# A change to a kernel

A Trainium2 kernel in raw Bass. Each change is traced through the code before it is run; then its result is given, and at the end why.

## The inputs

From the reference program:

~~~python
kernel_name = 'mk_conv_preact_d1_conv_nchw64_3bdc3f'
_drawn_inputs = setup_inputs
def setup_inputs(seed: int = 0):
    np.random.seed(seed)
    _w = jnp.asarray
    def _rec_inputs():
        import jax
        import jax.numpy as jnp
        _gk = jax.random.key(seed)
        x = -7.791e-05 + 0.5477 * jax.random.normal(jax.random.fold_in(_gk, 1), (16, 64, 256, 256), jnp.float32)
        return x
    x = _rec_inputs()
    def _L0_conv_setup():
        import jax, jax.numpy as jnp
        import numpy as np
        EPS = 0.001
        key = jax.random.key(seed)
        k1, k2 = jax.random.split(key)
        B, C, W, H = (16, 64, 256, 256)
        x = jax.random.normal(k1, (B, C, W, H), dtype=jnp.float32)
        keep = (jax.random.uniform(k2, (B, W, H)) < 0.3).astype(jnp.float32)
        x = x * keep[:, None, :, :]
        return {'x': x}
    _L0_conv_all = _L0_conv_setup()
    _L0_conv_in = {k: v for k, v in _L0_conv_all.items() if k in ()}
    del _L0_conv_all
    return {
        "x": x,
    }
def setup_inputs(seed=0):
    import zlib
    import numpy as np
    out = dict(_drawn_inputs(seed))
    spreads = {}
    factors = {}
    for name, (base, spread) in spreads.items():
        noise = np.random.default_rng([zlib.crc32(name.encode()), seed]).standard_normal(out[name].shape)
        drawn = base * np.exp(spread * noise) if base else spread * noise
        out[name] = jnp.asarray(drawn.astype(out[name].dtype))
    for name, factor in factors.items():
        out[name] = (out[name] * factor).astype(out[name].dtype)
    return out
~~~

## The kernel

This version passes the check below.

~~~python
from contextlib import ExitStack
import concourse.bass as bass
from concourse import mybir
ALU = mybir.AluOpType
ACT = mybir.ActivationFunctionType
F32 = mybir.dt.float32
BF16 = mybir.dt.bfloat16
I32 = mybir.dt.int32
AX_X = mybir.AxisListType.X
P = 128
GROUPS = 32
GN_EPS = 1e-5
BN_EPS = 1e-3
RING = 8
SPARE = 2
SUB_BLOCKS = 2
G_BUFS = 4
def norm_conv_kernel(nc: bass.Bass, x: bass.AP, out: bass.AP):
    B, C, W, H = x.shape
    HALVES = P // C
    N = W * H // HALVES
    BLOCKS = P // HALVES
    BLK = N // BLOCKS
    CHUNK = N // RING
    SUB = SUB_BLOCKS * BLK
    CHUNK_BLOCKS = CHUNK // BLK
    CHUNK_SUBS = CHUNK // SUB
    IMAGE_SUBS = N // SUB
    HALF_SUBS = IMAGE_SUBS // 2
    GROUP_P = P // GROUPS
    TILES = B * IMAGE_SUBS
    CONSTS = 9
    STORES = [B] * (RING - SPARE) + [B - 1] * SPARE + [1] * SPARE
    STATS = 6
    assert P % C == 0 and IMAGE_SUBS % G_BUFS == 0 and BLK <= 512 and CHUNK_SUBS * RING == IMAGE_SUBS and B >= 4
    x_rows = x.rearrange("b c w h -> b (c w h)").rearrange("b (p n) -> b p n", p=P)
    out_rows = out.rearrange("b c w h -> b (c w h)").rearrange("b (p n) -> b p n", p=P)
    ctx = ExitStack()
    with ctx:
        def sb(name, shape, dt=F32):
            return ctx.enter_context(nc.sbuf_tensor(name, shape, dt))
        def psum(name, shape):
            return ctx.enter_context(nc.psum_tensor(name, shape, F32))
        def sem(name):
            return ctx.enter_context(nc.semaphore(name))
        slots = sb("slots", [P, RING + SPARE, CHUNK])
        g = sb("g", [P, G_BUFS, SUB])
        nonzero = sb("nonzero", [P, B, BLK], BF16)
        stats = sb("stats", [P, RING, CHUNK_BLOCKS * STATS])
        mean_var = sb("mean_var", [P, 2])
        ch_stats = sb("ch_stats", [P, 2, B])
        ch_mean = ch_stats[:, 0, :]
        ch_var = ch_stats[:, 1, :]
        group_mean = sb("group_mean", [P, B])
        group_rstd = sb("group_rstd", [P, B])
        dev = sb("dev", [P, B])
        work_a = sb("work_a", [P, B])
        work_b = sb("work_b", [P, B])
        group_var = sb("group_var", [P, B])
        group_std = sb("group_std", [P, B])
        col = sb("col", [P, 8])
        bn_mean, bn_sum, n_max, bn_var, bn_std, bn_w, bn_inv, inv_total = (col[:, i:i + 1] for i in range(8))
        n_part = sb("n_part", [P, B])
        carrier = sb("carrier", [P, 1])[:, :]
        n_row = sb("n_row", [P, 1])[:, :]
        left_out = sb("left_out", [1, 1], I32)
        parity = sb("parity", [P, HALVES, C])
        band = sb("band", [P, 2 * P])
        group_avg = sb("group_avg", [P, P])
        chan_avg = sb("chan_avg", [P, P])
        ones = sb("ones", [P, P])
        first_x = sb("first_x", [P, B])
        first_g = sb("first_g", [P, B])
        first_m = sb("first_m", [P, B])
        first_out = sb("first_out", [P, B])
        pad = sb("pad", [P, B])
        has_pad = sb("has_pad", [P, B])
        tile_sums = sb("tile_sums", [P, 2])
        tile_acc = sb("tile_acc", [P, 1])[:, :]
        tile_x = slots[:, 0, 0:SUB]
        tile_y = slots[:, 1, 0:SUB]
        tile_c = slots[:, 2, 0:SUB]
        SPREAD_SLOT = 4
        spread = slots[:, SPREAD_SLOT, :].bitcast(BF16)[:, 0:BLOCKS * P] if CHUNK * 2 >= BLOCKS * P else \
            sb("spread", [P, BLOCKS * P], BF16)[:, :]
        pos_sum = [psum(f"pos_sum{i}", [P, BLK]) for i in range(2)]
        small_ps = psum("small_ps", [P, B])
        mask_ps = psum("mask_ps", [P, SUB_BLOCKS, 512])
        consts_ready = sem("consts_ready")
        band_ready = sem("band_ready")
        aggregated = sem("aggregated")
        kept = sem("kept")
        loaded = [sem(f"loaded{s}") for s in range(RING + SPARE)]
        stored = [sem(f"stored{s}") for s in range(RING + SPARE)]
        chunk_summed = sem("chunk_summed")
        dve_step = sem("dve_step")
        small_in = sem("small_in")
        small_out = sem("small_out")
        sqrt_in = sem("sqrt_in")
        sqrt_out = sem("sqrt_out")
        g_ready = sem("g_ready")
        g_summed = sem("g_summed")
        out_ready = sem("out_ready")
        mask_done = sem("mask_done")
        flag_ready = sem("flag_ready")
        spread_ready = sem("spread_ready")
        first_loaded = sem("first_loaded")
        first_mask = sem("first_mask")
        first_done = sem("first_done")
        first_stored = sem("first_stored")
        tile_loaded = sem("tile_loaded")
        tile_mask = sem("tile_mask")
        tile_step = sem("tile_step")
        tile_used = sem("tile_used")
        tile_out = sem("tile_out")
        tile_stored = sem("tile_stored")
        def column_slot(o_is_first, o_is_second, c):
            if o_is_first:
                return c
            if o_is_second:
                return RING + c if c < SPARE else c - SPARE
            return (c - SPARE) % RING
        def columns(c):
            return slice(c * CHUNK, (c + 1) * CHUNK)
        def load(sp, b, c, s):
            sp.dma_start(slots[:, s, :], x_rows[b, :, columns(c)]).then_inc(loaded[s], 16)
        block = ctx.enter_context(nc.Block())
        @block.sync
        def _(sp):
            for c in range(RING):
                load(sp, 0, c, c)
            with sp.Fori(1, B) as b:
                for c in range(RING):
                    sp.wait_ge(chunk_summed, b * RING + (c + 1 - RING))
                    load(sp, b, c, c)
            for c in range(RING):
                s = column_slot(False, True, c)
                if c >= SPARE:
                    sp.wait_ge(stored[s], 16)
                load(sp, 0, c, s)
            with sp.Fori(1, B - 1) as b:
                for c in range(RING):
                    s = column_slot(False, False, c)
                    sp.wait_ge(stored[s], b * 16 + (16 if c >= SPARE else 0))
                    load(sp, b, c, s)
            for s in range(RING + SPARE):
                sp.wait_ge(stored[s], STORES[s] * 16)
            sp.wait_ge(flag_ready, 1)
            any_left_out = sp.value_load(left_out[0:1, 0:1], min_val=0, max_val=B * W * H)
            with sp.If(any_left_out > 0):
                with nc.allow_non_contiguous_dma("the first position of every channel"):
                    sp.dma_start(first_x[:, :], x_rows.rearrange("b p n -> p b n")[:, :, 0]).then_inc(first_loaded, 16)
                for sweep in range(2):
                    with sp.Fori(0, B) as b:
                        with sp.Fori(0, IMAGE_SUBS) as t:
                            sp.wait_ge(tile_used, b * IMAGE_SUBS + t + (sweep * TILES + 1))
                            sp.dma_start(tile_x, x_rows[b, :, bass.ds(t * SUB, SUB)]).then_inc(tile_loaded, 16)
                sp.sem_inc(tile_stored, 16)
                with sp.Fori(0, B) as b:
                    with sp.Fori(0, IMAGE_SUBS) as t:
                        sp.wait_ge(tile_used, b * IMAGE_SUBS + t + (2 * TILES + 1))
                        sp.dma_start(tile_x, x_rows[b, :, bass.ds(t * SUB, SUB)]).then_inc(tile_loaded, 16)
                        sp.wait_ge(tile_out, b * IMAGE_SUBS + t + 1)
                        sp.dma_start(out_rows[b, :, bass.ds(t * SUB, SUB)], tile_y).then_inc(tile_stored, 16)
                sp.wait_ge(tile_stored, (TILES + 1) * 16)
                sp.wait_ge(first_done, 1)
                with nc.allow_non_contiguous_dma("the first position of every channel"):
                    sp.dma_start(out_rows.rearrange("b p n -> p b n")[0:P:HALVES, :, 0],
                                 first_out[0:P:HALVES, :]).then_inc(first_stored, 16)
                sp.wait_ge(first_stored, 16)
            sp.nop()
        @block.gpsimd
        def _(pool):
            pool.memset(ones[:, :], 1.0).then_inc(consts_ready, 1)
            pool.memset(parity[:, :, :], 1.0).then_inc(consts_ready, 1)
            pool.memset(group_avg[:, :], 1.0 / GROUP_P).then_inc(consts_ready, 1)
            pool.memset(chan_avg[:, :], 1.0 / (HALVES * B)).then_inc(consts_ready, 1)
            pool.wait_ge(consts_ready, 4)
            pool.affine_select(out=parity[:, :, :], in_=parity[:, :, :], compare_op=ALU.is_equal, fill=0.0, base=0,
                               pattern=[[-1, HALVES], [-HALVES, C]], channel_multiplier=1).then_inc(consts_ready, 1)
            def keep_blocks(t, width, step):
                v = t.rearrange("p (i j) -> p i j", j=width)
                pool.affine_select(out=v, in_=v, compare_op=ALU.is_ge, fill=0.0, base=0,
                                   pattern=[[-width, v.shape[1]], [0, width]],
                                   channel_multiplier=step).then_inc(consts_ready, 1)
            def keep_blocks_end(t, width, step):
                v = t.rearrange("p (i j) -> p i j", j=width)
                pool.affine_select(out=v, in_=v, compare_op=ALU.is_ge, fill=0.0, base=width - step,
                                   pattern=[[width, v.shape[1]], [0, width]],
                                   channel_multiplier=-step).then_inc(consts_ready, 1)
            keep_blocks(group_avg[:, :], GROUP_P, 1)
            keep_blocks(chan_avg[:, :], HALVES, 1)
            pool.wait_ge(consts_ready, 7)
            keep_blocks_end(group_avg[:, :], GROUP_P, 1)
            keep_blocks_end(chan_avg[:, :], HALVES, 1)
            pool.wait_ge(flag_ready, 1)
            any_left_out = pool.value_load(left_out[0:1, 0:1], min_val=0, max_val=B * W * H)
            with pool.If(any_left_out > 0):
                pool.wait_ge(stored[SPREAD_SLOT], STORES[SPREAD_SLOT] * 16)
                v = spread.rearrange("q (k c h) -> q k c h", c=C, h=HALVES)
                pool.memset(spread, 1.0).then_inc(spread_ready, 1)
                pool.wait_ge(spread_ready, 1)
                pool.affine_select(out=v, in_=v, compare_op=ALU.is_equal, fill=0.0, base=0,
                                   pattern=[[-HALVES, BLOCKS], [0, C], [-1, HALVES]],
                                   channel_multiplier=1).then_inc(spread_ready, 1)
            pool.nop()
        @block.scalar
        def _(act):
            for n in range(2):
                act.wait_ge(sqrt_in, n + 1)
                nc.scalar.activation(*((group_std[:, :], group_var[:, :]), (bn_std, bn_var))[n],
                                     ACT.Sqrt).then_inc(sqrt_out, 1)
            def store(b, o, c, s):
                act.wait_ge(out_ready, o * IMAGE_SUBS + (c + 1) * CHUNK_SUBS)
                act.dma_start(out_rows[b, :, columns(c)], slots[:, s, :]).then_inc(stored[s], 16)
            for c in range(RING):
                store(B - 1, 0, c, column_slot(True, False, c))
            for c in range(RING):
                store(0, 1, c, column_slot(False, True, c))
            with act.Fori(1, B - 1) as b:
                for c in range(RING):
                    store(b, b + 1, c, column_slot(False, False, c))
            act.wait_ge(flag_ready, 1)
            any_left_out = act.value_load(left_out[0:1, 0:1], min_val=0, max_val=B * W * H)
            with act.If(any_left_out > 0):
                act.wait_ge(sqrt_in, 3)
                nc.scalar.activation(bn_std, bn_var, ACT.Sqrt).then_inc(sqrt_out, 1)
            act.nop()
        @block.tensor
        def _(pe):
            def small(n, lhsT, rhs, width):
                pe.wait_ge(small_in, n)
                nc.tensor.matmul(small_ps[:, 0:width], lhsT, rhs, start=True, stop=True).then_inc(small_out, 1)
            pe.wait_ge(consts_ready, CONSTS)
            small(1, group_avg[:, :], ch_mean, B)
            small(2, group_avg[:, :], work_b[:, :], B)
            small(3, chan_avg[:, :], bn_sum, 1)
            small(4, chan_avg[:, :], bn_sum, 1)
            def sum_image(o, first):
                for s in range(IMAGE_SUBS):
                    half = s // HALF_SUBS
                    if s % HALF_SUBS == 0 and not first:
                        pe.wait_ge(mask_done, o * 2 + (half - 1))
                    pe.wait_ge(g_ready, o * IMAGE_SUBS + (s + 1))
                    for j in range(SUB_BLOCKS):
                        k = s * SUB_BLOCKS + j
                        last = nc.tensor.matmul(pos_sum[half][:, :], band[:, P - HALVES * k:2 * P - HALVES * k],
                                                g[:, s % G_BUFS, j * BLK:(j + 1) * BLK],
                                                start=(s % HALF_SUBS == 0 and j == 0),
                                                stop=(s % HALF_SUBS == HALF_SUBS - 1 and j == SUB_BLOCKS - 1))
                    last.then_inc(g_summed, 1)
            pe.wait_ge(band_ready, 2)
            sum_image(0, True)
            with pe.Fori(1, B) as o:
                sum_image(o, False)
            small(5, ones[:, :], n_row, 1)
            pe.wait_ge(flag_ready, 1)
            any_left_out = pe.value_load(left_out[0:1, 0:1], min_val=0, max_val=B * W * H)
            with pe.If(any_left_out > 0):
                pe.wait_ge(spread_ready, 2)
                nc.tensor.matmul(mask_ps[:, 0, 0:B], spread[:, 0:P], nonzero[:, :, 0],
                                 start=True, stop=True).then_inc(first_mask, 1)
                small(6, ones[:, :], n_part[:, :], B)
                for sweep in range(3):
                    with pe.Fori(0, B) as b:
                        with pe.Fori(0, IMAGE_SUBS) as t:
                            pe.wait_ge(tile_used, b * IMAGE_SUBS + t + (sweep * TILES + 1))
                            for j in range(SUB_BLOCKS):
                                last = nc.tensor.matmul(mask_ps[:, j, 0:BLK],
                                                        spread[:, bass.ds(t * (SUB_BLOCKS * P) + j * P, P)],
                                                        nonzero[:, b, :], start=True, stop=True)
                            last.then_inc(tile_mask, 1)
                    if sweep < 2:
                        small(7 + sweep, chan_avg[:, :], bn_sum, 1)
            pe.nop()
        def general_vector(dve, link, small, rsqrt):
            even = band[:, P:P + 1]
            dve.wait_ge(first_mask, 1)
            link(nc.vector.tensor_copy(first_m[:, :], mask_ps[:, 0, 0:B]))
            small(6)
            link(nc.vector.tensor_reduce(n_max, small_ps[:, :], AX_X, ALU.max))
            link(nc.vector.tensor_scalar(pad[:, :], small_ps[:, :], -1.0, n_max, ALU.mult, ALU.add))
            link(nc.vector.tensor_scalar(has_pad[:, :], pad[:, :], 0.0, None, ALU.is_gt))
            link(nc.vector.tensor_scalar(pad[:, :], pad[:, :], even, None, ALU.mult))
            link(nc.vector.tensor_scalar(inv_total, n_max, float(B), 1.0, ALU.mult, ALU.max))
            link(nc.vector.reciprocal(inv_total, inv_total))
            dve.wait_ge(first_loaded, 16)
            link(nc.vector.tensor_tensor(first_g[:, :], first_x[:, :], group_mean[:, :], ALU.subtract))
            link(nc.vector.tensor_tensor(first_g[:, :], first_g[:, :], group_rstd[:, :], ALU.mult))
            ops = [0]
            def sweep(n, tile_steps, done):
                with dve.Fori(0, B) as b:
                    with dve.Fori(0, IMAGE_SUBS) as t:
                        i = dve.snap(b * IMAGE_SUBS + t)
                        dve.wait_ge(tile_loaded, i * 16 + (n * TILES + 1) * 16)
                        dve.wait_ge(tile_mask, i + (n * TILES + 1))
                        if n == 2:
                            dve.wait_ge(tile_stored, (i + 1) * 16)
                        todo = tile_steps(b)
                        for k, step in enumerate(todo):
                            step().then_inc(tile_step, 1)
                            dve.wait_ge(tile_step, i * len(todo) + (ops[0] + k + 1))
                        for s in done:
                            dve.sem_inc(s, 1)
                ops[0] += TILES * len(todo)
            x_t = tile_x.rearrange("p (k j) -> p k j", k=SUB_BLOCKS)
            a_t, b_t, c_t, y_t = (v.rearrange("p (k j) -> p k j", k=SUB_BLOCKS)
                                  for v in (g[:, 0, :], g[:, 1, :], tile_c, tile_y))
            m_t = mask_ps[:, :, 0:BLK]
            V = nc.vector
            def g_of(b):
                return lambda: V.tensor_scalar(a_t, x_t, group_mean[:, bass.ds(b, 1)], group_rstd[:, bass.ds(b, 1)],
                                               ALU.subtract, ALU.mult)
            link(V.memset(tile_sums[:, :], 0.0))
            dve.sem_inc(tile_used, 1)
            sweep(0, lambda b: [
                g_of(b),
                lambda: V.scalar_tensor_tensor(out=b_t, in0=a_t, scalar=1.0, in1=m_t, op0=ALU.mult, op1=ALU.mult,
                                               accum_out=tile_acc),
                lambda: V.tensor_tensor(tile_sums[:, 0:1], tile_sums[:, 0:1], tile_acc, ALU.add),
            ], [tile_used])
            link(V.tensor_tensor(work_a[:, :], pad[:, :], first_g[:, :], ALU.mult))
            link(V.tensor_reduce(bn_w, work_a[:, :], AX_X, ALU.add))
            link(V.tensor_tensor(bn_sum, bn_w, tile_sums[:, 0:1], ALU.add))
            small(7)
            link(V.tensor_scalar(bn_mean, small_ps[:, 0:1], float(HALVES * B), inv_total, ALU.mult, ALU.mult))
            sweep(1, lambda b: [
                g_of(b),
                lambda: V.tensor_scalar(b_t, a_t, bn_mean, None, ALU.subtract),
                lambda: V.tensor_tensor(a_t, b_t, m_t, ALU.mult),
                lambda: V.scalar_tensor_tensor(out=b_t, in0=a_t, scalar=1.0, in1=a_t, op0=ALU.mult, op1=ALU.mult,
                                               accum_out=tile_acc),
                lambda: V.tensor_tensor(tile_sums[:, 1:2], tile_sums[:, 1:2], tile_acc, ALU.add),
            ], [tile_used])
            link(V.tensor_scalar(work_a[:, :], first_g[:, :], bn_mean, None, ALU.subtract))
            link(V.tensor_tensor(work_a[:, :], work_a[:, :], work_a[:, :], ALU.mult))
            link(V.tensor_tensor(work_a[:, :], work_a[:, :], pad[:, :], ALU.mult))
            link(V.tensor_reduce(bn_w, work_a[:, :], AX_X, ALU.add))
            link(V.tensor_tensor(bn_sum, bn_w, tile_sums[:, 1:2], ALU.add))
            small(8)
            link(V.tensor_scalar(bn_var, small_ps[:, 0:1], float(HALVES * B), inv_total, ALU.mult, ALU.mult))
            link(V.tensor_scalar(bn_var, bn_var, BN_EPS, None, ALU.add))
            rsqrt(3, bn_inv, bn_var, bn_std, bn_w)
            link(V.tensor_tensor(first_m[:, :], first_m[:, :], has_pad[:, :], ALU.max))
            link(V.tensor_scalar(work_a[:, :], first_m[:, :], -1.0, 1.0, ALU.mult, ALU.add))
            link(V.scalar_tensor_tensor(out=work_a[:, :], in0=first_m[:, :], scalar=bn_inv, in1=work_a[:, :],
                                        op0=ALU.mult, op1=ALU.add))
            link(V.tensor_tensor(first_g[:, :], first_g[:, :], work_a[:, :], ALU.mult))
            V.tensor_tensor(first_out[:, :], first_g[:, :], first_x[:, :], ALU.add).then_inc(first_done, 1)
            sweep(2, lambda b: [
                g_of(b),
                lambda: V.tensor_scalar(b_t, m_t, -1.0, 1.0, ALU.mult, ALU.add),
                lambda: V.scalar_tensor_tensor(out=c_t, in0=m_t, scalar=bn_inv, in1=b_t, op0=ALU.mult, op1=ALU.add),
                lambda: V.tensor_tensor(b_t, a_t, c_t, ALU.mult),
                lambda: V.tensor_tensor(y_t, b_t, x_t, ALU.add),
            ], [tile_used, tile_out])
        @block.vector
        def _(dve):
            steps = [0]
            def link(ins):
                steps[0] += 1
                ins.then_inc(dve_step, 1)
                dve.wait_ge(dve_step, steps[0])
            nc.vector.memset(band[:, :], 0.0).then_inc(band_ready, 1)
            dve.wait_ge(band_ready, 1)
            dve.wait_ge(consts_ready, CONSTS)
            nc.vector.tensor_reduce(band[:, P:P + HALVES], parity[:, :, :], AX_X, ALU.add).then_inc(band_ready, 1)
            with dve.Fori(0, B) as b:
                for c in range(RING):
                    dve.wait_ge(loaded[c], (b + 1) * 16)
                    for k in range(CHUNK_BLOCKS):
                        last = nc.vector.bn_stats(stats[:, c, k * STATS:(k + 1) * STATS],
                                                  slots[:, c, k * BLK:(k + 1) * BLK])
                    last.then_inc(chunk_summed, 1)
                dve.wait_ge(chunk_summed, (b + 1) * RING)
                nc.vector.memset(carrier, 0.0)
                nc.vector.bn_aggr(mean_var[:, :], stats.rearrange("p c s -> p (c s)")).then_inc(aggregated, 1)
                dve.wait_ge(aggregated, b + 1)
                nc.vector.tensor_copy(ch_stats[:, :, b], mean_var[:, :]).then_inc(kept, 1)
            dve.wait_ge(kept, B)
            def small(n):
                dve.sem_inc(small_in, 1)
                dve.wait_ge(small_out, n)
            def rsqrt(n, out_, var, std, t):
                dve.sem_inc(sqrt_in, 1)
                dve.wait_ge(sqrt_out, n)
                link(nc.vector.reciprocal(out_, std))
                link(nc.vector.tensor_tensor(t, out_, out_, ALU.mult))
                link(nc.vector.tensor_tensor(t, t, var, ALU.mult))
                link(nc.vector.tensor_scalar(t, t, -0.5, 1.5, ALU.mult, ALU.add))
                link(nc.vector.tensor_tensor(out_, out_, t, ALU.mult))
            small(1)
            link(nc.vector.tensor_copy(group_mean[:, :], small_ps[:, :]))
            link(nc.vector.tensor_tensor(dev[:, :], ch_mean, group_mean[:, :], ALU.subtract))
            link(nc.vector.tensor_tensor(work_a[:, :], dev[:, :], dev[:, :], ALU.mult))
            link(nc.vector.tensor_tensor(work_b[:, :], work_a[:, :], ch_var, ALU.add))
            small(2)
            link(nc.vector.tensor_scalar(group_var[:, :], small_ps[:, :], GN_EPS, None, ALU.add))
            rsqrt(1, group_rstd[:, :], group_var[:, :], group_std[:, :], work_a[:, :])
            link(nc.vector.tensor_tensor(dev[:, :], dev[:, :], group_rstd[:, :], ALU.mult))
            link(nc.vector.tensor_reduce(bn_sum, dev[:, :], AX_X, ALU.add))
            small(3)
            link(nc.vector.tensor_copy(bn_mean, small_ps[:, 0:1]))
            link(nc.vector.tensor_scalar(dev[:, :], dev[:, :], bn_mean, None, ALU.subtract))
            link(nc.vector.tensor_tensor(dev[:, :], dev[:, :], dev[:, :], ALU.mult))
            link(nc.vector.tensor_tensor(work_a[:, :], group_rstd[:, :], group_rstd[:, :], ALU.mult))
            link(nc.vector.tensor_tensor(work_a[:, :], work_a[:, :], ch_var, ALU.mult))
            link(nc.vector.tensor_tensor(work_a[:, :], work_a[:, :], dev[:, :], ALU.add))
            link(nc.vector.tensor_reduce(bn_sum, work_a[:, :], AX_X, ALU.add))
            small(4)
            link(nc.vector.tensor_scalar(bn_var, small_ps[:, 0:1], BN_EPS, None, ALU.add))
            rsqrt(2, bn_inv, bn_var, bn_std, bn_w)
            def normalise(b, o, s, slot, loads, first):
                if s % CHUNK_SUBS == 0:
                    dve.wait_ge(loaded[slot], loads * 16)
                if not first or s >= G_BUFS:
                    dve.wait_ge(g_summed, o * IMAGE_SUBS + (s + 1 - G_BUFS))
                    dve.wait_ge(out_ready, o * IMAGE_SUBS + (s + 1 - G_BUFS))
                nc.vector.tensor_scalar(g[:, s % G_BUFS, :], sub_tile(slot, s), group_mean[:, bass.ds(b, 1)],
                                        group_rstd[:, bass.ds(b, 1)], ALU.subtract, ALU.mult).then_inc(g_ready, 1)
            def add_residual(o, s, slot):
                dve.wait_ge(g_ready, o * IMAGE_SUBS + (s + 1))
                nc.vector.scalar_tensor_tensor(out=sub_tile(slot, s), in0=g[:, s % G_BUFS, :], scalar=bn_inv,
                                               in1=sub_tile(slot, s), op0=ALU.mult, op1=ALU.add).then_inc(out_ready, 1)
            def take_mask(b, o, half):
                dve.wait_ge(g_summed, o * IMAGE_SUBS + (half + 1) * HALF_SUBS)
                rows = slice(half * (P // 2), (half + 1) * (P // 2))
                nc.vector.tensor_scalar(nonzero[rows, b, :], pos_sum[half][rows, :], 0.0, 0.0, ALU.not_equal, ALU.add,
                                        accum_out=n_part[rows, bass.ds(b, 1)]).then_inc(mask_done, 1)
            def sub_tile(slot, s):
                h = s % CHUNK_SUBS
                return slots[:, slot, h * SUB:(h + 1) * SUB]
            def image(b, o, b_before, where, loads, slot_before):
                for s in range(IMAGE_SUBS):
                    c = s // CHUNK_SUBS
                    normalise(b, o, s, where(c), loads(c), b_before is None)
                    if s:
                        add_residual(o, s - 1, where((s - 1) // CHUNK_SUBS))
                    elif b_before is not None:
                        add_residual(o - 1, IMAGE_SUBS - 1, slot_before)
                    if s == 2 and b_before is not None:
                        take_mask(b_before, o - 1, 1)
                    if s == HALF_SUBS + 2:
                        take_mask(b, o, 0)
            image(B - 1, 0, None, lambda c: column_slot(True, False, c), lambda c: B, None)
            image(0, 1, B - 1, lambda c: column_slot(False, True, c),
                  lambda c: 1 if c < SPARE else B + 1, column_slot(True, False, RING - 1))
            assert column_slot(False, True, RING - 1) == column_slot(False, False, RING - 1)
            with dve.Fori(1, B - 1) as b:
                image(b, b + 1, b - 1, lambda c: column_slot(False, False, c),
                      lambda c: b + (B + 1 if c >= SPARE else B), column_slot(False, False, RING - 1))
            add_residual(B - 1, IMAGE_SUBS - 1, column_slot(False, False, RING - 1))
            take_mask(B - 2, B - 1, 1)
            dve.wait_ge(mask_done, 2 * B)
            link(nc.vector.tensor_reduce(n_row, n_part[:, :], AX_X, ALU.add))
            small(5)
            nc.vector.tensor_scalar(left_out[0:1, 0:1], small_ps[0:1, 0:1], -1.0, float(B * W * H),
                                    ALU.mult, ALU.add).then_inc(flag_ready, 1)
            dve.wait_ge(flag_ready, 1)
            any_left_out = dve.value_load(left_out[0:1, 0:1], min_val=0, max_val=B * W * H)
            with dve.If(any_left_out > 0):
                general_vector(dve, link, small, rsqrt)
            dve.nop()
def kernel(x):
    import numpy as _np
    import concourse.bacc as _bacc
    from concourse.bass_utils import run_bass_kernel_spmd as _run
    nc = _bacc.Bacc("TRN2", target_bir_lowering=False, num_devices=1)
    a = _np.ascontiguousarray(x)
    x_dram = nc.dram_tensor("in_x_dram", a.shape, mybir.dt.from_np(a.dtype), kind="ExternalInput").ap()
    out_dram = nc.dram_tensor("out_0_dram", a.shape, F32, kind="ExternalOutput").ap()
    norm_conv_kernel(nc, x_dram, out_dram)
    r = _run(nc, [{"in_x_dram": a}], core_ids=[0])
    return r.results[0]["out_0_dram"]
~~~

## The check

Each version is built for the chip and then run in the instruction-level simulator with its race detector on. The run must end, and the outputs must be finite and agree with the reference within bounds. A version can fail by a data race, a semaphore race, a deadlock, NaN or inf, wrong values, a read of memory that it has not written, or a refusal by the build. The simulator fills memory that was never written with NaN and refuses most reads of bytes that still belong to an earlier tile.

## Change 1, to the kernel above

~~~diff
--- before.py
+++ after.py
@@ -5,16 +5,19 @@
 ACT = mybir.ActivationFunctionType
 F32 = mybir.dt.float32
 BF16 = mybir.dt.bfloat16
+U8 = mybir.dt.uint8
 I32 = mybir.dt.int32
 AX_X = mybir.AxisListType.X
 P = 128
 GROUPS = 32
 GN_EPS = 1e-5
 BN_EPS = 1e-3
-RING = 8
-SPARE = 2
+RING = 16
+SPARE = 6
 SUB_BLOCKS = 2
 G_BUFS = 4
+MASK_LAG = 3
+LEAD = 2
 def norm_conv_kernel(nc: bass.Bass, x: bass.AP, out: bass.AP):
     B, C, W, H = x.shape
     HALVES = P // C
@@ -29,10 +32,10 @@
     HALF_SUBS = IMAGE_SUBS // 2
     GROUP_P = P // GROUPS
     TILES = B * IMAGE_SUBS
-    CONSTS = 9
+    CONSTS = 11
     STORES = [B] * (RING - SPARE) + [B - 1] * SPARE + [1] * SPARE
     STATS = 6
-    assert P % C == 0 and IMAGE_SUBS % G_BUFS == 0 and BLK <= 512 and CHUNK_SUBS * RING == IMAGE_SUBS and B >= 4
+    assert 2 * C == P and IMAGE_SUBS % G_BUFS == 0 and BLK <= 512 and CHUNK_SUBS * RING == IMAGE_SUBS and B >= 4 and LEAD <= CHUNK_SUBS
     x_rows = x.rearrange("b c w h -> b (c w h)").rearrange("b (p n) -> b p n", p=P)
     out_rows = out.rearrange("b c w h -> b (c w h)").rearrange("b (p n) -> b p n", p=P)
     ctx = ExitStack()
@@ -45,7 +48,7 @@
             return ctx.enter_context(nc.semaphore(name))
         slots = sb("slots", [P, RING + SPARE, CHUNK])
         g = sb("g", [P, G_BUFS, SUB])
-        nonzero = sb("nonzero", [P, B, BLK], BF16)
+        nonzero = sb("nonzero", [P, B, BLK], U8)
         stats = sb("stats", [P, RING, CHUNK_BLOCKS * STATS])
         mean_var = sb("mean_var", [P, 2])
         ch_stats = sb("ch_stats", [P, 2, B])
@@ -69,6 +72,7 @@
         group_avg = sb("group_avg", [P, P])
         chan_avg = sb("chan_avg", [P, P])
         ones = sb("ones", [P, P])
+        eps = sb("eps", [P, 2])
         first_x = sb("first_x", [P, B])
         first_g = sb("first_g", [P, B])
         first_m = sb("first_m", [P, B])
@@ -80,9 +84,11 @@
         tile_x = slots[:, 0, 0:SUB]
         tile_y = slots[:, 1, 0:SUB]
         tile_c = slots[:, 2, 0:SUB]
-        SPREAD_SLOT = 4
-        spread = slots[:, SPREAD_SLOT, :].bitcast(BF16)[:, 0:BLOCKS * P] if CHUNK * 2 >= BLOCKS * P else \
-            sb("spread", [P, BLOCKS * P], BF16)[:, :]
+        image_mask = slots[:, 3, :].bitcast(BF16)[:, 0:BLK]
+        first_mask = sb("first_mask", [P, B], BF16)
+        SPREAD_SLOTS = range(4, 4 + -(-BLOCKS * P * 2 // (CHUNK * 4)))
+        spread = slots[:, SPREAD_SLOTS[0]:SPREAD_SLOTS[-1] + 1, :].rearrange("p s n -> p (s n)") \
+            .bitcast(BF16)[:, 0:BLOCKS * P]
         pos_sum = [psum(f"pos_sum{i}", [P, BLK]) for i in range(2)]
         small_ps = psum("small_ps", [P, B])
         mask_ps = psum("mask_ps", [P, SUB_BLOCKS, 512])
@@ -105,7 +111,8 @@
         flag_ready = sem("flag_ready")
         spread_ready = sem("spread_ready")
         first_loaded = sem("first_loaded")
-        first_mask = sem("first_mask")
+        first_spread = sem("first_spread")
+        mask_given = sem("mask_given")
         first_done = sem("first_done")
         first_stored = sem("first_stored")
         tile_loaded = sem("tile_loaded")
@@ -175,28 +182,25 @@
             pool.memset(parity[:, :, :], 1.0).then_inc(consts_ready, 1)
             pool.memset(group_avg[:, :], 1.0 / GROUP_P).then_inc(consts_ready, 1)
             pool.memset(chan_avg[:, :], 1.0 / (HALVES * B)).then_inc(consts_ready, 1)
-            pool.wait_ge(consts_ready, 4)
+            pool.memset(eps[:, 0:1], GN_EPS).then_inc(consts_ready, 1)
+            pool.memset(eps[:, 1:2], BN_EPS).then_inc(consts_ready, 1)
+            pool.wait_ge(consts_ready, 6)
             pool.affine_select(out=parity[:, :, :], in_=parity[:, :, :], compare_op=ALU.is_equal, fill=0.0, base=0,
                                pattern=[[-1, HALVES], [-HALVES, C]], channel_multiplier=1).then_inc(consts_ready, 1)
-            def keep_blocks(t, width, step):
-                v = t.rearrange("p (i j) -> p i j", j=width)
-                pool.affine_select(out=v, in_=v, compare_op=ALU.is_ge, fill=0.0, base=0,
-                                   pattern=[[-width, v.shape[1]], [0, width]],
-                                   channel_multiplier=step).then_inc(consts_ready, 1)
-            def keep_blocks_end(t, width, step):
-                v = t.rearrange("p (i j) -> p i j", j=width)
-                pool.affine_select(out=v, in_=v, compare_op=ALU.is_ge, fill=0.0, base=width - step,
-                                   pattern=[[width, v.shape[1]], [0, width]],
-                                   channel_multiplier=-step).then_inc(consts_ready, 1)
-            keep_blocks(group_avg[:, :], GROUP_P, 1)
-            keep_blocks(chan_avg[:, :], HALVES, 1)
-            pool.wait_ge(consts_ready, 7)
-            keep_blocks_end(group_avg[:, :], GROUP_P, 1)
-            keep_blocks_end(chan_avg[:, :], HALVES, 1)
+            for base, step in ((0, 1), (None, -1)):
+                for t, width in ((group_avg, GROUP_P), (chan_avg, HALVES)):
+                    v = t[:, :].rearrange("p (i j) -> p i j", j=width)
+                    pool.affine_select(out=v, in_=v, compare_op=ALU.is_ge, fill=0.0,
+                                       base=width - 1 if base is None else base,
+                                       pattern=[[-width * step, P // width], [0, width]],
+                                       channel_multiplier=step).then_inc(consts_ready, 1)
+                if step == 1:
+                    pool.wait_ge(consts_ready, 9)
             pool.wait_ge(flag_ready, 1)
             any_left_out = pool.value_load(left_out[0:1, 0:1], min_val=0, max_val=B * W * H)
             with pool.If(any_left_out > 0):
-                pool.wait_ge(stored[SPREAD_SLOT], STORES[SPREAD_SLOT] * 16)
+                for s in SPREAD_SLOTS:
+                    pool.wait_ge(stored[s], STORES[s] * 16)
                 v = spread.rearrange("q (k c h) -> q k c h", c=C, h=HALVES)
                 pool.memset(spread, 1.0).then_inc(spread_ready, 1)
                 pool.wait_ge(spread_ready, 1)
@@ -206,10 +210,11 @@
             pool.nop()
         @block.scalar
         def _(act):
-            for n in range(2):
-                act.wait_ge(sqrt_in, n + 1)
-                nc.scalar.activation(*((group_std[:, :], group_var[:, :]), (bn_std, bn_var))[n],
-                                     ACT.Sqrt).then_inc(sqrt_out, 1)
+            act.wait_ge(consts_ready, CONSTS)
+            act.wait_ge(small_out, 2)
+            nc.scalar.activation(group_std[:, :], small_ps[:, :], ACT.Sqrt, bias=eps[:, 0:1]).then_inc(sqrt_out, 1)
+            act.wait_ge(small_out, 4)
+            nc.scalar.activation(bn_std, small_ps[:, 0:1], ACT.Sqrt, bias=eps[:, 1:2]).then_inc(sqrt_out, 1)
             def store(b, o, c, s):
                 act.wait_ge(out_ready, o * IMAGE_SUBS + (c + 1) * CHUNK_SUBS)
                 act.dma_start(out_rows[b, :, columns(c)], slots[:, s, :]).then_inc(stored[s], 16)
@@ -223,7 +228,7 @@
             act.wait_ge(flag_ready, 1)
             any_left_out = act.value_load(left_out[0:1, 0:1], min_val=0, max_val=B * W * H)
             with act.If(any_left_out > 0):
-                act.wait_ge(sqrt_in, 3)
+                act.wait_ge(sqrt_in, 1)
                 nc.scalar.activation(bn_std, bn_var, ACT.Sqrt).then_inc(sqrt_out, 1)
             act.nop()
         @block.tensor
@@ -258,26 +263,29 @@
             any_left_out = pe.value_load(left_out[0:1, 0:1], min_val=0, max_val=B * W * H)
             with pe.If(any_left_out > 0):
                 pe.wait_ge(spread_ready, 2)
-                nc.tensor.matmul(mask_ps[:, 0, 0:B], spread[:, 0:P], nonzero[:, :, 0],
-                                 start=True, stop=True).then_inc(first_mask, 1)
+                pe.wait_ge(mask_given, 1)
+                nc.tensor.matmul(mask_ps[:, 0, 0:B], spread[:, 0:P], first_mask[:, :],
+                                 start=True, stop=True).then_inc(first_spread, 1)
                 small(6, ones[:, :], n_part[:, :], B)
                 for sweep in range(3):
                     with pe.Fori(0, B) as b:
+                        pe.wait_ge(mask_given, b + (sweep * B + 2))
                         with pe.Fori(0, IMAGE_SUBS) as t:
                             pe.wait_ge(tile_used, b * IMAGE_SUBS + t + (sweep * TILES + 1))
                             for j in range(SUB_BLOCKS):
                                 last = nc.tensor.matmul(mask_ps[:, j, 0:BLK],
                                                         spread[:, bass.ds(t * (SUB_BLOCKS * P) + j * P, P)],
-                                                        nonzero[:, b, :], start=True, stop=True)
+                                                        image_mask, start=True, stop=True)
                             last.then_inc(tile_mask, 1)
                     if sweep < 2:
                         small(7 + sweep, chan_avg[:, :], bn_sum, 1)
             pe.nop()
-        def general_vector(dve, link, small, rsqrt):
+        def general_vector(dve, link, give, rsqrt_column):
             even = band[:, P:P + 1]
-            dve.wait_ge(first_mask, 1)
+            nc.vector.tensor_copy(first_mask[:, :], nonzero[:, :, 0]).then_inc(mask_given, 1)
+            dve.wait_ge(first_spread, 1)
             link(nc.vector.tensor_copy(first_m[:, :], mask_ps[:, 0, 0:B]))
-            small(6)
+            give(6)
             link(nc.vector.tensor_reduce(n_max, small_ps[:, :], AX_X, ALU.max))
             link(nc.vector.tensor_scalar(pad[:, :], small_ps[:, :], -1.0, n_max, ALU.mult, ALU.add))
             link(nc.vector.tensor_scalar(has_pad[:, :], pad[:, :], 0.0, None, ALU.is_gt))
@@ -290,6 +298,7 @@
             ops = [0]
             def sweep(n, tile_steps, done):
                 with dve.Fori(0, B) as b:
+                    nc.vector.tensor_copy(image_mask, nonzero[:, b, :]).then_inc(mask_given, 1)
                     with dve.Fori(0, IMAGE_SUBS) as t:
                         i = dve.snap(b * IMAGE_SUBS + t)
                         dve.wait_ge(tile_loaded, i * 16 + (n * TILES + 1) * 16)
@@ -321,8 +330,7 @@
             ], [tile_used])
             link(V.tensor_tensor(work_a[:, :], pad[:, :], first_g[:, :], ALU.mult))
             link(V.tensor_reduce(bn_w, work_a[:, :], AX_X, ALU.add))
-            link(V.tensor_tensor(bn_sum, bn_w, tile_sums[:, 0:1], ALU.add))
-            small(7)
+            give(7, V.tensor_tensor(bn_sum, bn_w, tile_sums[:, 0:1], ALU.add))
             link(V.tensor_scalar(bn_mean, small_ps[:, 0:1], float(HALVES * B), inv_total, ALU.mult, ALU.mult))
             sweep(1, lambda b: [
                 g_of(b),
@@ -336,11 +344,13 @@
             link(V.tensor_tensor(work_a[:, :], work_a[:, :], work_a[:, :], ALU.mult))
             link(V.tensor_tensor(work_a[:, :], work_a[:, :], pad[:, :], ALU.mult))
             link(V.tensor_reduce(bn_w, work_a[:, :], AX_X, ALU.add))
-            link(V.tensor_tensor(bn_sum, bn_w, tile_sums[:, 1:2], ALU.add))
-            small(8)
+            give(8, V.tensor_tensor(bn_sum, bn_w, tile_sums[:, 1:2], ALU.add))
             link(V.tensor_scalar(bn_var, small_ps[:, 0:1], float(HALVES * B), inv_total, ALU.mult, ALU.mult))
             link(V.tensor_scalar(bn_var, bn_var, BN_EPS, None, ALU.add))
-            rsqrt(3, bn_inv, bn_var, bn_std, bn_w)
+            dve.sem_inc(sqrt_in, 1)
+            dve.wait_ge(sqrt_out, 3)
+            link(V.tensor_scalar(bn_var, bn_var, -0.5, None, ALU.mult))
+            rsqrt_column(bn_inv, bn_var, bn_std, bn_w)
             link(V.tensor_tensor(first_m[:, :], first_m[:, :], has_pad[:, :], ALU.max))
             link(V.tensor_scalar(work_a[:, :], first_m[:, :], -1.0, 1.0, ALU.mult, ALU.add))
             link(V.scalar_tensor_tensor(out=work_a[:, :], in0=first_m[:, :], scalar=bn_inv, in1=work_a[:, :],
@@ -357,10 +367,24 @@
         @block.vector
         def _(dve):
             steps = [0]
-            def link(ins):
+            def note(ins):
                 steps[0] += 1
                 ins.then_inc(dve_step, 1)
+            def link(ins):
+                note(ins)
                 dve.wait_ge(dve_step, steps[0])
+            def give(n, ins=None, meanwhile=()):
+                if ins is None:
+                    dve.sem_inc(small_in, 1)
+                else:
+                    ins.then_inc(small_in, 1)
+                for step in meanwhile:
+                    step()
+                dve.wait_ge(small_out, n)
+            def rsqrt_column(out_, half_var, std, t):
+                link(nc.vector.reciprocal(out_, std))
+                link(nc.vector.tensor_scalar(t, half_var, out_, out_, ALU.mult, ALU.mult))
+                link(nc.vector.tensor_scalar(out_, t, 1.5, out_, ALU.add, ALU.mult))
             nc.vector.memset(band[:, :], 0.0).then_inc(band_ready, 1)
             dve.wait_ge(band_ready, 1)
             dve.wait_ge(consts_ready, CONSTS)
@@ -378,38 +402,9 @@
                 dve.wait_ge(aggregated, b + 1)
                 nc.vector.tensor_copy(ch_stats[:, :, b], mean_var[:, :]).then_inc(kept, 1)
             dve.wait_ge(kept, B)
-            def small(n):
-                dve.sem_inc(small_in, 1)
-                dve.wait_ge(small_out, n)
-            def rsqrt(n, out_, var, std, t):
-                dve.sem_inc(sqrt_in, 1)
-                dve.wait_ge(sqrt_out, n)
-                link(nc.vector.reciprocal(out_, std))
-                link(nc.vector.tensor_tensor(t, out_, out_, ALU.mult))
-                link(nc.vector.tensor_tensor(t, t, var, ALU.mult))
-                link(nc.vector.tensor_scalar(t, t, -0.5, 1.5, ALU.mult, ALU.add))
-                link(nc.vector.tensor_tensor(out_, out_, t, ALU.mult))
-            small(1)
-            link(nc.vector.tensor_copy(group_mean[:, :], small_ps[:, :]))
-            link(nc.vector.tensor_tensor(dev[:, :], ch_mean, group_mean[:, :], ALU.subtract))
-            link(nc.vector.tensor_tensor(work_a[:, :], dev[:, :], dev[:, :], ALU.mult))
-            link(nc.vector.tensor_tensor(work_b[:, :], work_a[:, :], ch_var, ALU.add))
-            small(2)
-            link(nc.vector.tensor_scalar(group_var[:, :], small_ps[:, :], GN_EPS, None, ALU.add))
-            rsqrt(1, group_rstd[:, :], group_var[:, :], group_std[:, :], work_a[:, :])
-            link(nc.vector.tensor_tensor(dev[:, :], dev[:, :], group_rstd[:, :], ALU.mult))
-            link(nc.vector.tensor_reduce(bn_sum, dev[:, :], AX_X, ALU.add))
-            small(3)
-            link(nc.vector.tensor_copy(bn_mean, small_ps[:, 0:1]))
-            link(nc.vector.tensor_scalar(dev[:, :], dev[:, :], bn_mean, None, ALU.subtract))
-            link(nc.vector.tensor_tensor(dev[:, :], dev[:, :], dev[:, :], ALU.mult))
-            link(nc.vector.tensor_tensor(work_a[:, :], group_rstd[:, :], group_rstd[:, :], ALU.mult))
-            link(nc.vector.tensor_tensor(work_a[:, :], work_a[:, :], ch_var, ALU.mult))
-            link(nc.vector.tensor_tensor(work_a[:, :], work_a[:, :], dev[:, :], ALU.add))
-            link(nc.vector.tensor_reduce(bn_sum, work_a[:, :], AX_X, ALU.add))
-            small(4)
-            link(nc.vector.tensor_scalar(bn_var, small_ps[:, 0:1], BN_EPS, None, ALU.add))
-            rsqrt(2, bn_inv, bn_var, bn_std, bn_w)
+            def product_with_sum(out_, a, b, total):
+                return nc.vector.scalar_tensor_tensor(out=out_, in0=a, scalar=1.0, in1=b, op0=ALU.mult,
+                                                      op1=ALU.mult, accum_out=total)
             def normalise(b, o, s, slot, loads, first):
                 if s % CHUNK_SUBS == 0:
                     dve.wait_ge(loaded[slot], loads * 16)
@@ -430,17 +425,43 @@
             def sub_tile(slot, s):
                 h = s % CHUNK_SUBS
                 return slots[:, slot, h * SUB:(h + 1) * SUB]
+            dve.sem_inc(small_in, 1)
+            dve.wait_ge(small_out, 1)
+            note(nc.vector.tensor_copy(group_mean[:, :], small_ps[:, :]))
+            link(nc.vector.tensor_tensor(dev[:, :], ch_mean, small_ps[:, :], ALU.subtract))
+            link(nc.vector.tensor_tensor(work_a[:, :], dev[:, :], dev[:, :], ALU.mult))
+            give(2, nc.vector.tensor_tensor(work_b[:, :], work_a[:, :], ch_var, ALU.add))
+            note(nc.vector.tensor_scalar(group_var[:, :], small_ps[:, :], GN_EPS, None, ALU.add))
+            dve.wait_ge(sqrt_out, 1)
+            link(nc.vector.reciprocal(group_rstd[:, :], group_std[:, :]))
+            link(nc.vector.scalar_tensor_tensor(out=work_a[:, :], in0=group_rstd[:, :], scalar=-0.5,
+                                                in1=group_rstd[:, :], op0=ALU.mult, op1=ALU.mult))
+            link(nc.vector.tensor_tensor(work_a[:, :], work_a[:, :], group_var[:, :], ALU.mult))
+            link(nc.vector.scalar_tensor_tensor(out=group_rstd[:, :], in0=work_a[:, :], scalar=1.5,
+                                                in1=group_rstd[:, :], op0=ALU.add, op1=ALU.mult))
+            give(3, product_with_sum(dev[:, :], dev[:, :], group_rstd[:, :], bn_sum), meanwhile=[
+                lambda: link(nc.vector.tensor_tensor(work_a[:, :], group_rstd[:, :], group_rstd[:, :], ALU.mult)),
+                lambda: note(product_with_sum(work_a[:, :], work_a[:, :], ch_var, bn_w)),
+                lambda: normalise(B - 1, 0, 0, 0, B, True),
+            ])
+            link(nc.vector.tensor_scalar(dev[:, :], dev[:, :], small_ps[:, 0:1], None, ALU.subtract))
+            link(product_with_sum(work_b[:, :], dev[:, :], dev[:, :], bn_sum))
+            give(4, nc.vector.tensor_tensor(bn_sum, bn_sum, bn_w, ALU.add), meanwhile=[
+                lambda: normalise(B - 1, 0, 1, 0, B, True),
+            ])
+            note(nc.vector.tensor_scalar(bn_var, small_ps[:, 0:1], BN_EPS, -0.5, ALU.add, ALU.mult))
+            dve.wait_ge(sqrt_out, 2)
+            rsqrt_column(bn_inv, bn_var, bn_std, bn_w)
             def image(b, o, b_before, where, loads, slot_before):
-                for s in range(IMAGE_SUBS):
-                    c = s // CHUNK_SUBS
-                    normalise(b, o, s, where(c), loads(c), b_before is None)
-                    if s:
-                        add_residual(o, s - 1, where((s - 1) // CHUNK_SUBS))
-                    elif b_before is not None:
-                        add_residual(o - 1, IMAGE_SUBS - 1, slot_before)
-                    if s == 2 and b_before is not None:
+                for s in range(LEAD if b_before is None else 0, IMAGE_SUBS):
+                    normalise(b, o, s, where(s // CHUNK_SUBS), loads(s // CHUNK_SUBS), b_before is None)
+                    if s >= LEAD:
+                        add_residual(o, s - LEAD, where((s - LEAD) // CHUNK_SUBS))
+                    else:
+                        add_residual(o - 1, IMAGE_SUBS - LEAD + s, slot_before)
+                    if s == MASK_LAG and b_before is not None:
                         take_mask(b_before, o - 1, 1)
-                    if s == HALF_SUBS + 2:
+                    if s == HALF_SUBS + MASK_LAG:
                         take_mask(b, o, 0)
             image(B - 1, 0, None, lambda c: column_slot(True, False, c), lambda c: B, None)
             image(0, 1, B - 1, lambda c: column_slot(False, True, c),
@@ -449,17 +470,17 @@
             with dve.Fori(1, B - 1) as b:
                 image(b, b + 1, b - 1, lambda c: column_slot(False, False, c),
                       lambda c: b + (B + 1 if c >= SPARE else B), column_slot(False, False, RING - 1))
-            add_residual(B - 1, IMAGE_SUBS - 1, column_slot(False, False, RING - 1))
+            for s in range(IMAGE_SUBS - LEAD, IMAGE_SUBS):
+                add_residual(B - 1, s, column_slot(False, False, RING - 1))
             take_mask(B - 2, B - 1, 1)
             dve.wait_ge(mask_done, 2 * B)
-            link(nc.vector.tensor_reduce(n_row, n_part[:, :], AX_X, ALU.add))
-            small(5)
+            give(5, nc.vector.tensor_reduce(n_row, n_part[:, :], AX_X, ALU.add))
             nc.vector.tensor_scalar(left_out[0:1, 0:1], small_ps[0:1, 0:1], -1.0, float(B * W * H),
                                     ALU.mult, ALU.add).then_inc(flag_ready, 1)
             dve.wait_ge(flag_ready, 1)
             any_left_out = dve.value_load(left_out[0:1, 0:1], min_val=0, max_val=B * W * H)
             with dve.If(any_left_out > 0):
-                general_vector(dve, link, small, rsqrt)
+                general_vector(dve, link, give, rsqrt_column)
             dve.nop()
 def kernel(x):
     import numpy as _np
~~~

### Trace

1. Hunks, in order.
 - Constants: `RING` 16, `SPARE` 6, `MASK_LAG` 3, `LEAD` 2, `CONSTS` 11; the assert changes.
 - Buffers: `nonzero` becomes uint8. `eps`, `image_mask` (slot 3), `first_mask` (now a buffer) and `SPREAD_SLOTS` are new.
 - Semaphores: `first_spread` and `mask_given`.
 - Pool: two `eps` memsets and a merged select loop.
 - Scalar: both Sqrts read `small_ps` directly with an `eps` bias, after `small_out`.
 - Tensor: the general path reads `first_mask` and `image_mask`.
 - Vector: `note`, `give` and `rsqrt_column`; the statistics chain is rewritten; two early `normalise` calls; residuals lag by two.

2. Shapes: N=32768, BLK=512, CHUNK=2048, SUB=1024, CHUNK_SUBS=2, IMAGE_SUBS=32, HALF_SUBS=16. The assert holds: 2·64=128, 32%4=0, 2·16=32, LEAD 2≤2.

3. Does SBUF still fit? Bytes per partition:
 - slots 22·8192=180224, g 16384, nonzero 8192, stats 1536: together 206336.
 - mean_var 8, ch_stats 128, seven [P,B] arrays 448, col 32, n_part 64, carrier, n_row and left_out 12: 692.
 - parity 512, band 1024, three [P,P] 1536, eps 8, six first/pad arrays 384, tile_sums 8, tile_acc 4, first_mask 32: 3508.
 - Total 210536. The Trainium skill's SBUF page gives about 208 KiB usable, leaving about 2,300. Rounding the seven tiny tensors to 32 bytes costs under 200. It fits. PSUM holds 2+1+2 banks.

4. Slot bookkeeping. The first pass stores slots 0..15 once. The second uses 16..21 for c<6 and 0..9 for c≥6. Each of 14 later images uses 10..15 and 0..9. Slots 0..9 get 1+1+14=16 stores, 10..15 get 15, and 16..21 get 1, matching `STORES`. Loads: slot 0 at `b`=1 is B+2=18, and `b + (B+1)` gives 18; slot 10 at `b`=1 is 17, and `b + B` gives 17. Load waits at b=1 are 16 for slot 10 and 32 for slot 0; at b=14, 224 and 240. Each is reached by the preceding image's store of that slot.

5. Constants: six memsets, `wait_ge(consts_ready, 6)`, parity 7, two selects 9, wait 9, two more 11. The second trip has base `width - 1`, pattern step +width and multiplier -1, identical to the removed `keep_blocks_end`. The scalar engine waits for 11 before reading `eps`.

6. Can the lag of two deadlock? For o=0, `normalise` 0 and 1 run inside `give`, and the loop starts at s=2, adding residual 0. At s=4 it waits for `out_ready` 1 with two already issued, and for `g_summed` 1. At s=19 `g_summed` must reach 16; the mask then also needs 16, all of half 0. For o≥1, s=0 and 1 finish the previous sub-tiles 30 and 31, and s=3 takes the old half 1, waiting for o·32, before PE needs `mask_done` 2o at its s=16. PE at s=0 needs 2o-1, given at the previous image's s=19. The last image finishes 30 and 31 after the loop, raising `out_ready` to 512 and releasing the last store. No cycle appears.

7. Boundary slots: image o=1 gets `column_slot(True, False, 15)`=15. In the loop slot 9 serves both kinds of predecessor, as the assert says. Sub-tiles 30 and 31 share chunk 15, so one `slot_before` suffices.

8. Statistics chain: which reads lack a wait? `note` on `group_mean` raises `dve_step` to 1, and the next `link` waits for 2, covering both. `work_b` raises `small_in` at completion. `group_var` is noted, and the link on the reciprocal waits for it. `dev` and its accumulator raise `small_in`; `small_out` 3 stands behind that, so the later `dev` read is ordered. `bn_w` is noted, and the link on `dev` minus the mean waits for it before `bn_w` is added. PE has finished reading `bn_sum` before it is rewritten, because `small_out` 3 has been waited on.

9. Arithmetic: `work_a` = -0.5·r·r, times `group_var`, plus 1.5, times r is the same Newton step. In `rsqrt_column`, `half_var` holds -0.5·var, giving (t+1.5)·r. The general path takes its square root first and then scales `bn_var`, after `sqrt_out` 3. The sum of dev² plus var·rstd² is unchanged.

10. Operands: `small_ps[:, 0:1]` as a pointer scalar in PSUM sits beside an SBUF tensor. The skill's PSUM page limits tensor inputs from PSUM to one and does not count pointer scalars. Sqrt reads PSUM and writes SBUF with a [P,1] bias, which is legal. The uint8 mask holds 0 or 1 exactly and is written to SBUF.

11. Does the scalar read of `small_ps` race with a write? PE's third small matmul needs `small_in` 3, raised after `dve.wait_ge(sqrt_out, 1)`; the fifth follows `sqrt_out` 2. Both reads are fenced from the overwrite.

12. Do the two reads themselves collide? After `small_out` 2, the scalar engine's Sqrt and `note(nc.vector.tensor_scalar(group_var..., small_ps...` both start on that bank with no order between them; the same happens after 4 with `bn_var`. The skill's PSUM page counts read against read by two engines in one bank and quadrant as a collision on silicon. This is a real hardware hazard. No byte is written in that window, so a detector of conflicting accesses sees two reads of unchanged data; whether it also reports read pairs by bank is not stated in the printed lines. This stays open as the main risk.

13. General path: spread needs 16384 bytes, slots 4 and 5, both waited on by the pool. `image_mask` in slot 3 is written after `first_loaded`, which follows all stores. Its rewrite for the next `b` follows `tile_mask` of the last tile, so PE has finished reading. PE waits `b + (sweep*B + 2)`: 2 first, 49 last, against 1+48 increments. `sqrt_in` 1 is its first increment. The small count continues 6, 7, 8.

14. Weighing: counts, slots, waits and values close. The riskiest new access is the scalar engine's Sqrt on `small_ps`; `dve.wait_ge(sqrt_out, 1)` closes it against the next matmul, but nothing orders it against the vector read of that bank. A pass is the likelier forecast, with a bank conflict as the alternative.

Verdict before the run: it passes the check (chance of passing: 66 in 100).

### Result

The version failed with a data race.

~~~text
PsumBankConflict: PSUM bank conflict (core 0): Activation READ(small_ps) and the earlier DVE READ(small_ps) both use PSUM bank 2, partitions 0-31, and nothing orders them: the earlier instruction is DVE instruction #1079 and engine Activation is only synchronized with DVE instructions through #1078.
Prior Instruction I-1280 : DVE TensorScalarPtr wait:S[small_out]>=2 out=[dt.float32@group_var_set:[[16, 128], [1, 16]]] in=[dt.float32@small_ps_set:[[16, 128], [1, 16]], 0.00001] op0=AluOpType.add reverse0=False op1=AluOpType.bypass reverse1=False apply_transpose=False is_tensor_scalar_addr=False is_scalar_tensor_tensor=False is_tensor_tensor_scan=False negate_second_output=False  update:S[dve_step]++1
Current Instruction I-512 : ACT Activation wait:S[small_out]>=2 out=[dt.float32@group_std_set:[[16, 128], [1, 16]]] in=[dt.float32@small_ps_set:[[16, 128], [1, 16]], dt.float32@eps_set:[[2, 128], [1, 1]], 1, 0] func=ActivationFunctionType.Sqrt  update:S[sqrt_out]++1
~~~

## Trying a fix

Step 12 found it: after `small_out` 2, ACT instruction I-512 and DVE instruction I-1280 both read `small_ps` in bank 2, unordered. The `bn_var` read after `small_out` 4 has the same slip. Each DVE read needs to follow the `sqrt_out` wait already printed below it.

~~~diff
--- before.py
+++ after.py
@@ -432,6 +432,6 @@
             link(nc.vector.tensor_tensor(work_a[:, :], dev[:, :], dev[:, :], ALU.mult))
             give(2, nc.vector.tensor_tensor(work_b[:, :], work_a[:, :], ch_var, ALU.add))
+            dve.wait_ge(sqrt_out, 1)
             note(nc.vector.tensor_scalar(group_var[:, :], small_ps[:, :], GN_EPS, None, ALU.add))
-            dve.wait_ge(sqrt_out, 1)
             link(nc.vector.reciprocal(group_rstd[:, :], group_std[:, :]))
             link(nc.vector.scalar_tensor_tensor(out=work_a[:, :], in0=group_rstd[:, :], scalar=-0.5,
@@ -450,6 +450,6 @@
                 lambda: normalise(B - 1, 0, 1, 0, B, True),
             ])
+            dve.wait_ge(sqrt_out, 2)
             note(nc.vector.tensor_scalar(bn_var, small_ps[:, 0:1], BN_EPS, -0.5, ALU.add, ALU.mult))
-            dve.wait_ge(sqrt_out, 2)
             rsqrt_column(bn_inv, bn_var, bn_std, bn_w)
             def image(b, o, b_before, where, loads, slot_before):
~~~

Each Sqrt signals `sqrt_out` at completion, so the vector read now starts after the scalar read has ended. Neither Sqrt needs the moved result, so no cycle arises. The `link` on the following reciprocal still covers the noted write, and no count or buffer changes. Earlier vector reads of the bank end before the matmul that releases ACT. The remaining risk is a later fault in the residual lag or general path that this early stop hid. Chance of passing: 87 in 100.

The patched version passed the check.

The run confirms that the patched version passes the check; it was not run on a chip. The patch cures the fault and gives up only the overlap of each Sqrt with the vector read beside it; both square roots still read PSUM directly. Only the first pair was reported, so the `bn_var` move was not shown necessary by a run of its own, though the code gives it the same shape.

## Why change 1 failed

The deciding rule is in the Trainium skill's PSUM page: two engines may not access one bank and quadrant at once, reads against reads included. The message applies it to an unordered pair.

Before the change only the vector engine read `small_ps`; each Sqrt took `group_var` or `bn_var` from SBUF after `sqrt_in`.

If the reads overlap on a chip, that page reports an error and mostly wrong data for the colliding readers.

The trace in hindsight. Step 12 found the pair and cited the rule, but then reasoned that a detector "sees two reads of unchanged data" and left the outcome open. That treated a bank conflict as an ordinary data race, where only a write matters. The printed order, `note(...group_var...)` before `dve.wait_ge(sqrt_out, 1)`, was sufficient, with that rule, to forecast the failure.

Step 14 then weighed the closed counts above an unordered pair that nothing excluded. Step 11's fences hold, but they concern only the next matmul that overwrites the bank.

Step 13's recount of `mask_given` holds: the waits run from 2 to 49, against one plus 48 increments. The patched version leaves those lines as they were.

The last sentence of step 4 is wrong in one case. At `b` = 1 the wait of 16 on slots 10 to 15 is met by their store in the first pass, image `B - 1`; the image just before, `o` = 1, stores slots 16 to 21 and 0 to 9. The wait is still met, so this slip does not bear on the failure.

To carry over. When a change lets a second engine access a PSUM bank and quadrant that another engine uses, look for something that orders the two accesses, even where they touch different columns: one semaphore releasing both engines leaves them unordered, and two reads already conflict.
